# Rebalancing the softplus stage of the mixer between the Scalar and Vector engines for the last token group, and reordering the Vector work ahead of the scan

A Trainium2 kernel in raw Bass, reviewed for correctness before it was run.

## The reference

~~~python
import numpy as np
import jax
import jax.numpy as jnp
def _softmax(x, axis=-1):
    return jax.nn.softmax(x, axis=axis)
def _gelu(x):
    return jax.nn.gelu(x, approximate=True)
def _silu(x):
    return jax.nn.silu(x)
def _sigmoid(x):
    return jax.nn.sigmoid(x)
def _layernorm(x, axis=-1, eps=1e-05):
    m = jnp.mean(x, axis=axis, keepdims=True)
    v = jnp.var(x, axis=axis, keepdims=True)
    return (x - m) / jnp.sqrt(v + eps)
def _scatter_add(tgt, idx, src, axis=0):
    return tgt.at[idx].add(src)
def _segment_sum(src, seg, n):
    return jax.ops.segment_sum(src, seg, n)
kernel_name = 'mk_hybrid_d1_jaxref_r8_b96e72'
def setup_inputs(seed: int=0):
    np.random.seed(seed)
    _w = jnp.asarray
    def _L0_attn_a_setup():
        import jax, jax.numpy as jnp
        import numpy as np
        D_MODEL = 128
        SCALE = float(np.sqrt(D_MODEL))
        key = jax.random.key(seed)
        k1, k2, k3 = jax.random.split(key, 3)
        input_data = jax.random.normal(k1, (4, 256, D_MODEL), dtype=jnp.float32)
        qk = jax.random.normal(k2, (D_MODEL, D_MODEL), dtype=jnp.float32) / SCALE
        ov = jax.random.normal(k3, (D_MODEL, D_MODEL), dtype=jnp.float32) / SCALE
        return {'input_data': input_data, 'qk': qk, 'ov': ov}
    _L0_attn_a_in = _L0_attn_a_setup()
    def _L0_attn_b_setup():
        import jax, jax.numpy as jnp
        import numpy as np
        EPS = 1e-05
        def layernorm(x, g, b):
            m = x.mean(-1, keepdims=True)
            v = x.var(-1, keepdims=True)
            return (x - m) / jnp.sqrt(v + EPS) * g + b
        def mamba(x, w_in, w_conv, b_conv, w_xproj, w_dt, b_dt, A_log, Dp, w_out):
            B, L, _ = x.shape
            d_inner, d_conv = w_conv.shape
            dt_rank = w_dt.shape[0]
            N = A_log.shape[1]
            xz = x @ w_in
            xm, z = jnp.split(xz, 2, axis=-1)
            xc = xm.transpose(0, 2, 1)
            xc = jax.lax.conv_general_dilated(xc, w_conv[:, None, :], window_strides=(1,), padding=[(d_conv - 1, 0)], feature_group_count=d_inner, dimension_numbers=('NCH', 'OIH', 'NCH'))
            xc = xc + b_conv[None, :, None]
            xm = jax.nn.silu(xc.transpose(0, 2, 1))
            proj = xm @ w_xproj
            dt = proj[..., :dt_rank]
            Bc = proj[..., dt_rank:dt_rank + N]
            Cc = proj[..., dt_rank + N:]
            delta = jax.nn.softplus(dt @ w_dt + b_dt)
            A = -jnp.exp(A_log)
            deltaA = jnp.exp(delta[..., None] * A)
            deltaBu = delta[..., None] * Bc[:, :, None, :] * xm[..., None]
            def step(h, inp):
                a, b, c = inp
                h = a * h + b
                y = (h * c[:, None, :]).sum(-1)
                return (h, y)
            h0 = jnp.zeros((B, d_inner, N), x.dtype)
            _, ys = jax.lax.scan(step, h0, (deltaA.transpose(1, 0, 2, 3), deltaBu.transpose(1, 0, 2, 3), Cc.transpose(1, 0, 2)))
            y = ys.transpose(1, 0, 2) + xm * Dp
            y = y * jax.nn.silu(z)
            return y @ w_out
        key = jax.random.key(seed)
        ks = jax.random.split(key, 8)
        d_model, d_inner, N, d_conv, dt_rank, d_ff = (128, 256, 16, 4, 64, 512)
        B, L = (2, 128)
        s = lambda d: 1.0 / np.sqrt(d)
        return {'x': jax.random.normal(ks[0], (B, L, d_model), jnp.float32), 'ln1_g': jnp.ones((d_model,), jnp.float32), 'ln1_b': jnp.zeros((d_model,), jnp.float32), 'w_in': jax.random.normal(ks[1], (d_model, 2 * d_inner), jnp.float32) * s(d_model), 'w_conv': jax.random.normal(ks[2], (d_inner, d_conv), jnp.float32) * s(d_conv), 'b_conv': jnp.zeros((d_inner,), jnp.float32), 'w_xproj': jax.random.normal(ks[3], (d_inner, dt_rank + 2 * N), jnp.float32) * s(d_inner), 'w_dt': jax.random.normal(ks[4], (dt_rank, d_inner), jnp.float32) * s(dt_rank), 'b_dt': jnp.zeros((d_inner,), jnp.float32), 'A_log': jnp.tile(jnp.log(jnp.arange(1, N + 1, dtype=jnp.float32)), (d_inner, 1)), 'Dp': jnp.ones((d_inner,), jnp.float32), 'w_out': jax.random.normal(ks[5], (d_inner, d_model), jnp.float32) * s(d_inner), 'ln2_g': jnp.ones((d_model,), jnp.float32), 'ln2_b': jnp.zeros((d_model,), jnp.float32), 'w_ff1': jax.random.normal(ks[6], (d_model, d_ff), jnp.float32) * s(d_model), 'b_ff1': jnp.zeros((d_ff,), jnp.float32), 'w_ff2': jax.random.normal(ks[7], (d_ff, d_model), jnp.float32) * s(d_ff), 'b_ff2': jnp.zeros((d_model,), jnp.float32)}
    _L0_attn_b_in = _L0_attn_b_setup()
    def _L0_ffn_setup():
        import jax, jax.numpy as jnp
        import numpy as np
        key = jax.random.key(seed)
        k0, k1, k2, k3 = jax.random.split(key, 4)
        B, S, D, F, E = (8, 256, 128, 256, 8)
        x = jax.random.normal(k0, (B, S, D), dtype=jnp.float32)
        Wg = jax.random.normal(k1, (D, E), dtype=jnp.float32) * 0.02
        W1 = jax.random.normal(k2, (E, D, F), dtype=jnp.float32) * 0.02
        W2 = jax.random.normal(k3, (E, F, D), dtype=jnp.float32) * 0.02
        return {'x': x, 'Wg': Wg, 'W1': W1, 'W2': W2}
    _L0_ffn_in = _L0_ffn_setup()
    _d = {'L0_attn_a_input_data': _L0_attn_a_in['input_data'], 'L0_attn_a_qk': _L0_attn_a_in['qk'], 'L0_attn_a_ov': _L0_attn_a_in['ov'], 'L0_attn_b_ln1_g': _L0_attn_b_in['ln1_g'], 'L0_attn_b_ln1_b': _L0_attn_b_in['ln1_b'], 'L0_attn_b_w_in': _L0_attn_b_in['w_in'], 'L0_attn_b_w_conv': _L0_attn_b_in['w_conv'], 'L0_attn_b_b_conv': _L0_attn_b_in['b_conv'], 'L0_attn_b_w_xproj': _L0_attn_b_in['w_xproj'], 'L0_attn_b_w_dt': _L0_attn_b_in['w_dt'], 'L0_attn_b_b_dt': _L0_attn_b_in['b_dt'], 'L0_attn_b_A_log': _L0_attn_b_in['A_log'], 'L0_attn_b_Dp': _L0_attn_b_in['Dp'], 'L0_attn_b_w_out': _L0_attn_b_in['w_out'], 'L0_attn_b_ln2_g': _L0_attn_b_in['ln2_g'], 'L0_attn_b_ln2_b': _L0_attn_b_in['ln2_b'], 'L0_attn_b_w_ff1': _L0_attn_b_in['w_ff1'], 'L0_attn_b_b_ff1': _L0_attn_b_in['b_ff1'], 'L0_attn_b_w_ff2': _L0_attn_b_in['w_ff2'], 'L0_attn_b_b_ff2': _L0_attn_b_in['b_ff2'], 'L0_ffn_Wg': _L0_ffn_in['Wg'], 'L0_ffn_W1': _L0_ffn_in['W1'], 'L0_ffn_W2': _L0_ffn_in['W2']}
    _x0 = _d['L0_attn_a_input_data']
    _d['L0_attn_a_input_data'] = jax.random.normal(jax.random.fold_in(jax.random.key(seed), 1), (16, 256, 128), dtype=_x0.dtype)
    del _x0
    return _d
def reference(L0_attn_a_input_data, L0_attn_a_qk, L0_attn_a_ov, L0_attn_b_ln1_g, L0_attn_b_ln1_b, L0_attn_b_w_in, L0_attn_b_w_conv, L0_attn_b_b_conv, L0_attn_b_w_xproj, L0_attn_b_w_dt, L0_attn_b_b_dt, L0_attn_b_A_log, L0_attn_b_Dp, L0_attn_b_w_out, L0_attn_b_ln2_g, L0_attn_b_ln2_b, L0_attn_b_w_ff1, L0_attn_b_b_ff1, L0_attn_b_w_ff2, L0_attn_b_b_ff2, L0_ffn_Wg, L0_ffn_W1, L0_ffn_W2):
    def _L0_attn_a_ref(input_data, qk, ov):
        import jax, jax.numpy as jnp
        import numpy as np
        D_MODEL = 128
        SCALE = float(np.sqrt(D_MODEL))
        S = input_data.shape[1]
        scores = jnp.einsum('bsd,de,bte->bst', input_data, qk, input_data) / SCALE
        causal = jnp.tril(jnp.ones((S, S), dtype=bool))
        scores = jnp.where(causal, scores, -jnp.inf)
        attn = jax.nn.softmax(scores, axis=-1)
        return jnp.einsum('bst,btd,de->bse', attn, input_data, ov)
    def _L0_attn_b_ref(x, ln1_g, ln1_b, w_in, w_conv, b_conv, w_xproj, w_dt, b_dt, A_log, Dp, w_out, ln2_g, ln2_b, w_ff1, b_ff1, w_ff2, b_ff2):
        import jax, jax.numpy as jnp
        import numpy as np
        EPS = 1e-05
        def layernorm(x, g, b):
            m = x.mean(-1, keepdims=True)
            v = x.var(-1, keepdims=True)
            return (x - m) / jnp.sqrt(v + EPS) * g + b
        def mamba(x, w_in, w_conv, b_conv, w_xproj, w_dt, b_dt, A_log, Dp, w_out):
            B, L, _ = x.shape
            d_inner, d_conv = w_conv.shape
            dt_rank = w_dt.shape[0]
            N = A_log.shape[1]
            xz = x @ w_in
            xm, z = jnp.split(xz, 2, axis=-1)
            xc = xm.transpose(0, 2, 1)
            xc = jax.lax.conv_general_dilated(xc, w_conv[:, None, :], window_strides=(1,), padding=[(d_conv - 1, 0)], feature_group_count=d_inner, dimension_numbers=('NCH', 'OIH', 'NCH'))
            xc = xc + b_conv[None, :, None]
            xm = jax.nn.silu(xc.transpose(0, 2, 1))
            proj = xm @ w_xproj
            dt = proj[..., :dt_rank]
            Bc = proj[..., dt_rank:dt_rank + N]
            Cc = proj[..., dt_rank + N:]
            delta = jax.nn.softplus(dt @ w_dt + b_dt)
            A = -jnp.exp(A_log)
            deltaA = jnp.exp(delta[..., None] * A)
            deltaBu = delta[..., None] * Bc[:, :, None, :] * xm[..., None]
            def step(h, inp):
                a, b, c = inp
                h = a * h + b
                y = (h * c[:, None, :]).sum(-1)
                return (h, y)
            h0 = jnp.zeros((B, d_inner, N), x.dtype)
            _, ys = jax.lax.scan(step, h0, (deltaA.transpose(1, 0, 2, 3), deltaBu.transpose(1, 0, 2, 3), Cc.transpose(1, 0, 2)))
            y = ys.transpose(1, 0, 2) + xm * Dp
            y = y * jax.nn.silu(z)
            return y @ w_out
        x = x + mamba(layernorm(x, ln1_g, ln1_b), w_in, w_conv, b_conv, w_xproj, w_dt, b_dt, A_log, Dp, w_out)
        h = layernorm(x, ln2_g, ln2_b)
        h = jax.nn.gelu(h @ w_ff1 + b_ff1) @ w_ff2 + b_ff2
        return x + h
    def _L0_ffn_ref(x, Wg, W1, W2):
        import jax, jax.numpy as jnp
        import numpy as np
        B, S, D = x.shape
        E = Wg.shape[1]
        T = B * S
        cap = max(1, T // E)
        xt = x.reshape(T, D)
        logits = xt @ Wg
        probs = jax.nn.softmax(logits, axis=-1)
        pT = probs.T
        _, top_idx = jax.lax.top_k(pT, cap)
        sel = jnp.zeros((E, T), dtype=bool).at[jnp.arange(E)[:, None], top_idx].set(True)
        masked = jnp.where(sel, pT, -jnp.inf)
        assigned = sel.any(axis=0)
        tok2exp = jnp.where(assigned, jnp.argmax(masked, axis=0), jnp.argmax(pT, axis=0))
        weights = jnp.take_along_axis(probs, tok2exp[:, None], axis=1)[:, 0]
        out = jnp.zeros_like(xt)
        for e in range(E):
            gate = jnp.where(tok2exp == e, weights, 0.0)
            h = jax.nn.gelu(xt @ W1[e], approximate=False) @ W2[e]
            out = out + gate[:, None] * h
        return out.reshape(B, S, D)
    x = L0_attn_a_input_data
    x = x + _L0_attn_a_ref(_layernorm(x, axis=-1), L0_attn_a_qk, L0_attn_a_ov)
    x = x + _L0_ffn_ref(_layernorm(x, axis=-1), L0_ffn_Wg, L0_ffn_W1, L0_ffn_W2)
    x = x + _L0_attn_b_ref(_layernorm(x, axis=-1), L0_attn_b_ln1_g, L0_attn_b_ln1_b, L0_attn_b_w_in, L0_attn_b_w_conv, L0_attn_b_b_conv, L0_attn_b_w_xproj, L0_attn_b_w_dt, L0_attn_b_b_dt, L0_attn_b_A_log, L0_attn_b_Dp, L0_attn_b_w_out, L0_attn_b_ln2_g, L0_attn_b_ln2_b, L0_attn_b_w_ff1, L0_attn_b_b_ff1, L0_attn_b_w_ff2, L0_attn_b_b_ff2)
    x = x + _L0_ffn_ref(_layernorm(x, axis=-1), L0_ffn_Wg, L0_ffn_W1, L0_ffn_W2)
    return x
_drawn_inputs = setup_inputs
def setup_inputs(seed=0):
    import zlib
    import numpy as np
    out = dict(_drawn_inputs(seed))
    spreads = {'L0_attn_b_ln1_g': (1.0, 0.2),
     'L0_attn_b_ln1_b': (0.0, 0.1),
     'L0_attn_b_b_conv': (0.0, 0.1),
     'L0_attn_b_b_dt': (0.0, 0.517),
     'L0_attn_b_Dp': (1.0, 0.2),
     'L0_attn_b_ln2_g': (1.0, 0.2),
     'L0_attn_b_ln2_b': (0.0, 0.1),
     'L0_attn_b_b_ff1': (0.0, 0.292),
     'L0_attn_b_b_ff2': (0.0, 0.1)}
    factors = {'L0_ffn_Wg': 6.723, 'L0_ffn_W1': 6.362, 'L0_ffn_W2': 6.316}
    for name, (base, spread) in spreads.items():
        noise = np.random.default_rng([zlib.crc32(name.encode()), seed]).standard_normal(out[name].shape)
        drawn = base * np.exp(spread * noise) if base else spread * noise
        out[name] = jnp.asarray(drawn.astype(out[name].dtype))
    for name, factor in factors.items():
        out[name] = (out[name] * factor).astype(out[name].dtype)
    return out
~~~

## The kernel before

This version passed the check below.

Parts that the change does not touch are left out, as marked.

~~~python
from contextlib import ExitStack
import concourse.bass as bass
from concourse import mybir
P = 128
ALU = mybir.AluOpType
ACT = mybir.ActivationFunctionType
AX = mybir.AxisListType.X
F32 = mybir.dt.float32
BF16 = mybir.dt.bfloat16
I32 = mybir.dt.int32
EPS = 1e-5
MASKED = -1e30
DIGITS = 15
class Chain:
    def __init__(self, eng, sem):
        self.eng, self.sem = eng, sem
        self.base, self.i, self.per, self.trips, self.k = 0, None, 0, 0, 0
    def loop(self, i, per, trips):
        self.base += self.k
        self.i, self.per, self.trips, self.k = i, per, trips, 0
    def end(self):
        assert self.k == self.per, (self.k, self.per)
        self.base += self.per * self.trips
        self.i, self.k = None, 0
    def step(self, ins):
        ins.then_inc(self.sem, 1)
        self.k += 1
    def wait(self):
        at = self.base + self.k
        self.eng.wait_ge(self.sem, at if self.i is None else self.i * self.per + at)
    def link(self, ins):
        self.step(ins)
        self.wait()
def hybrid_kernel(nc, x_in, qk, ov, ln1_g, ln1_b, w_in, w_conv, b_conv, w_xproj, w_dt, b_dt, A_log, Dp, w_out,
                  ln2_g, ln2_b, w_ff1, b_ff1, w_ff2, b_ff2, Wg, W1, W2, out, normed_rows, routed_out):
    B, S, D = x_in.shape
    T = B * S
    NT = T // P
    E = Wg.shape[1]
    F = W1.shape[2]
    FC = F // P
    CAP = max(1, T // E)
    RT = (T + E * (P - 1)) // P
    DI, TAPS = w_conv.shape
    NB = DI // P
    N = A_log.shape[1]
    R = w_dt.shape[0]
    FF = w_ff1.shape[1]
    FFC = FF // P
    G = 512
    NG = T // G
    GT = G // P
    GB = G // S
    PAD = TAPS - 1
    SP_ = S + PAD
    PR = R + 2 * N
    R8 = 8
    WIDE = 96
    LOW = 6
    assert NT * E == 256 and RT % 6 == 3 and FF == 2 * DI and TAPS == GT and S == 2 * P
    with ExitStack() as ctx:
        def sb(name, shape, dt=F32):
            return ctx.enter_context(nc.sbuf_tensor(name, shape, dt))
        def sem(name):
            return ctx.enter_context(nc.semaphore(name))
        bank = [ctx.enter_context(nc.psum_tensor(f"bank{k}", [P, 512], F32)) for k in range(4)]
        decay_ps = ctx.enter_context(nc.psum_tensor("decay_ps", [P, 2, NB, G], F32))
        bank += [decay_ps[:, s, b, :] for s in range(2) for b in range(NB)]
        bank = [b[:, :] for b in bank]
        X = sb("X", [P, NT, D])
# ... lines 71 to 78 left out
        XN = r_zs[:, 0, :].rearrange("p (j d) -> p j d", j=NT)
# ... lines 80 to 84 left out
        Y = r_zs[:, 1, :].rearrange("p (j d) -> p j d", j=NT)
        XA = r_delta[:, 0, :].rearrange("p (j d) -> p j d", j=NT)
# ... lines 87 to 95 left out
        bff2_low = early[0:3, 2432:2432 + D]
        work = sb("work", [P, max(6144, 2048 + B * SP_)])
        def carve(at, *shape):
            n = 1
# ... lines 100 to 140 left out
        proj = carve(0, 2, G)
        pos_part = [carve(4096, NB, G), carve(2048, NB, G)]
        ln_part = [carve(5120, NB, G), carve(3072, NB, G)]
        xaT = carve(2048, B, SP_)
        h = carve(0, 4, NB, G)
        decay = carve(4096, 2, NB, G)
        hT = carve(2048, FFC, G)
        xs_d = carve(4096, GT, P)
# ... lines 149 to 201 left out
        B_T = sb("B_T", [P, NT, N])
# ... lines 203 to 208 left out
        wdt_s = sb("wdt_s", [R, DI])
        bdt_s = sb("bdt_s", [P, NB])
        Aneg = sb("Aneg", [P, NB, N])
        Dp_s = sb("Dp_s", [P, NB])
# ... lines 213 to 296 left out
        m_raw_ps = sem("m_raw_ps")
        m_raw = sem("m_raw")
        m_abs = sem("m_abs")
        m_relu = sem("m_relu")
        m_soft = sem("m_soft")
        m_delta = sem("m_delta")
        m_du = sem("m_du")
        c_zero = sem("c_zero")
        c_uT_ps = sem("c_uT_ps")
        c_uT = sem("c_uT")
# ... lines 307 to 337 left out
        STEPS = NG * N
# ... lines 339 to 344 left out
        def apart(eng, semaphore, value):
            eng.wait_ge(semaphore, value)
            eng.sem_inc(s_passed, 1)
        block = ctx.enter_context(nc.Block())
        N_WEIGHTS = 17
        X1_BANK = (3, 1)
        UNFOLDED = NG - 3
        X0_BANK = {NG - 3: 6, NG - 2: 2, NG - 1: 7}
        SUM_LAG = 3
        DU_TURNS = (8, 10, 12, 14)
        OUT_BANK = 4
        TOKEN_BANK = (0, 2)
        LOGIT_BANK = 4
        HIDDEN_BANK = (2, 6, 7, 1)
        BEHIND = 3
        Y_LAG = 2
        Y_TURNS = (4, 6)
        GATES = (4, 6)
        FIRST = 1
        ATT_LOOP = (B - 4) // 2
        @block.sync
        def _(sp):
# ... lines 367 to 381 left out
            with nc.allow_non_contiguous_dma(reason="small weights"):
# ... lines 383 to 391 left out
                ld(wdt_s[:, :], w_dt)
                ld(bdt_s[:, :], b_dt.rearrange("(b p) -> p b", p=P))
                ld(Aneg[:, :, :], A_log.rearrange("(b p) n -> p b n", p=P))
                ld(Dp_s[:, :], Dp.rearrange("(b p) -> p b", p=P))
# ... lines 396 to 401 left out
            def routed_tiles(f):
                def store(i):
                    sp.wait_ge(f.y, i + 2)
                    sp.dma_start(rows(routed_out, i), ry).then_inc(f.stored, 16)
                sp.sem_inc(f.stored, 16)
                with sp.Fori(0, RT // 3) as i:
                    store(i)
# ... lines 409 to 434 left out
        def _(pool):
# ... lines 436 to 446 left out
            ch.link(pool.affine_select(out=mask[:, P:S], in_=mask[:, P:S], compare_op=ALU.is_ge, fill=MASKED, base=0,
                                       pattern=[[-1, P]], channel_multiplier=1))
            pool.sem_inc(s_first_const, 1)
            ch.step(pool.memset(not_before_b[:, :], -1.0))
            ch.step(pool.memset(resets[:, :, :], 1.0))
# ... lines 452 to 474 left out
            ch.step(pool.affine_select(out=blocks, in_=blocks, compare_op=ALU.is_ge, fill=0.0, base=0,
                                       pattern=[[-pairs, P // pairs], [0, pairs]], channel_multiplier=1))
            ch.wait()
            ch.step(pool.affine_select(out=blocks, in_=blocks, compare_op=ALU.is_ge, fill=0.0, base=pairs - 1,
                                       pattern=[[pairs, P // pairs], [0, pairs]], channel_multiplier=-1))
            ch.wait()
            pool.sem_inc(s_const, 1)
            pool.wait_ge(s_router, 32)
            half = D * E // 2
# ... lines 484 to 507 left out
            pool.wait_ge(m_delta, NG - 1)
            pool.wait_ge(m_relu, NG)
            pool.wait_ge(m_soft, NG)
            pool.tensor_tensor(delta[:, :, last_soft], pos_part[parts], ln_part[parts], ALU.add).then_inc(m_delta, 1)
            pool.wait_ge(m_delta, NG)
            pool.wait_ge(m_du, NG - 1)
# ... lines 514 to 522 left out
            ch.link(pool.memset(resets[:, :, 0:1], 0.0))
            pool.sem_inc(s_const, 1)
            pool.wait_ge(d_x, 1)
            slot_tables()
            routed(ffn[1])
        @block.scalar
        def _(act):
            ch = Chain(act, a_chain)
            A = nc.scalar.activation
            act.preload_act_table(ACT.Exp)
            def attend(n, c=0):
                s = (n + c) % 2 if isinstance(n, int) else c % 2
                def has(k):
                    return not isinstance(n, int) or 0 <= n + c + k < B
# ... lines 537 to 539 left out
                if has(0):
                    act.wait_ge(a_max, (n * 2) + (2 * c + 2))
                    A(pr_a[:, s, 0:P], sc_a[:, s, 0:P], ACT.Exp, scale=-1.0, bias=nmax[:, s, 0:1],
                      accum_out=psum_e[:, s, 0:1])
                    A(pr_a[:, s, P:P + S], sc_a[:, s, P:P + S], ACT.Exp, scale=-1.0, bias=nmax[:, s, 1:2],
                      accum_out=psum_e[:, s, 1:2]).then_inc(a_exp, 1)
                if has(1):
# ... lines 547 to 577 left out
            def route_ffn(f):
                act.wait_ge(f.shifted, 1)
                A(pe, pe, ACT.Exp).then_inc(f.exps, 1)
                for j in range(NT):
                    last = A(XN[:, j, :], X[:, j, :], ACT.Identity, scale=rs[:, j:j + 1], bias=nmr[:, j:j + 1])
                last.then_inc(f.turn.xs, 1)
                act.wait_ge(f.hot_tile, 1)
                A(tile_ids[:, 0], hot_tile, ACT.Copy, scale=rows_p[:, 0:1]).then_inc(f.tile_ids, 1)
                act.preload_act_table(ACT.Gelu)
                def tiles(i):
                    for s in range(3):
                        act.wait_ge(f.h_ps, i * 3 + (s + 1))
                        A(rhT[:, s], bank[s][:, 0:F], ACT.Gelu).then_inc(f.h, 1)
                with act.Fori(0, RT // 3) as i:
                    tiles(i)
            route_ffn(ffn[0])
            act.wait_ge(s_weights, 16 * (N_WEIGHTS - 1))
            ch.link(A(Aneg[:, :, :], Aneg[:, :, :], ACT.Exp))
            ch.link(A(Aneg[:, :, :], Aneg[:, :, :], ACT.Copy, scale=-1.0))
            act.preload_act_table(ACT.Silu)
            def second_block(g):
                act.wait_ge(m_conv, g + 1 + max(0, g - UNFOLDED))
                A(xm[:, 1, g * G:(g + 1) * G], conv_sum[:, g % 2], ACT.Silu, bias=bconv_s[:, 1:2]).then_inc(m_x1, 1)
                if g >= UNFOLDED:
                    act.wait_ge(m_conv, g + 2 + g - UNFOLDED)
                    A(xm[:, 0, tokens_of(g)], xm[:, 0, tokens_of(g)], ACT.Silu, bias=bconv_s[:, 0:1]).then_inc(m_xc, 1)
            def turned_group(g):
                act.wait_ge(m_turn.ps, g + 1)
                A(xaT[:, g * GB:(g + 1) * GB, PAD:SP_], bank[0].rearrange("p (q t) -> p q t", q=GB), ACT.Identity,
                  scale=g1[:, 0:1], bias=b1[:, 0:1]).then_inc(m_turn.xT, 1)
            def mixer_rows(g):
                act.wait_ge(m_factors, g + 1)
                if g > 1:
                    act.wait_ge(m_turn.ps, g - 1)
                for q in range(GT):
                    j = g * GT + q
                    last = A(xs[:, g % 2, q, :], X[:, j, :], ACT.Identity, scale=rs2[:, j:j + 1],
                             bias=nmr2[:, j:j + 1])
                last.then_inc(m_turn.xs, 1)
            act.wait_ge(s_prepared, 3 + NB)
            mixer_rows(0)
            turned_group(0)
            mixer_rows(1)
            for g in range(NG):
                at = slice(g * G, (g + 1) * G)
                if g < UNFOLDED:
                    turned_group(g + 1)
                    act.wait_ge(m_xc_ps, g + 1)
                    A(xm[:, 0, at], bank[2], ACT.Silu, bias=bconv_s[:, 0:1]).then_inc(m_xc, 1)
                if g > 1:
                    act.wait_ge(m_x1, g - 1)
                act.wait_ge(m_x1_ps, g + 1)
                A(conv_sum[:, g % 2], bank[X1_BANK[g % 2]], ACT.Copy, scale=wconv_s[:, 1, PAD:TAPS]).then_inc(m_taps, 1)
                if g >= UNFOLDED:
                    act.wait_ge(m_xc_ps, g + 1)
                    A(xm[:, 0, at], bank[X0_BANK[g]], ACT.Copy, scale=wconv_s[:, 0, PAD:TAPS]).then_inc(m_taps, 1)
                    if g + 1 < NG:
                        turned_group(g + 1)
                act.wait_ge(m_z_ps, g + 1)
                for b in range(NB):
                    last = A(zs[:, b, at], bank[4 + b], ACT.Silu)
                last.then_inc(m_z, 1)
                if g + 2 < NG:
                    mixer_rows(g + 2)
                if g > 0:
                    second_block(g - 1)
            def folded(g):
                s = g % 2
                if g > 1:
                    act.wait_ge(m_delta, g - 1)
                act.wait_ge(m_raw_ps, g + 1)
                A(ln_part[s][:, 1], bank[5 + 2 * s], ACT.Abs, bias=bdt_s[:, 1:2]).then_inc(m_abs, 1)
                ch.step(A(ln_part[s][:, 0], bank[4 + 2 * s], ACT.Abs, bias=bdt_s[:, 0:1]))
                A(pos_part[s][:, 0], bank[4 + 2 * s], ACT.Relu, bias=bdt_s[:, 0:1]).then_inc(m_raw, 1)
            def softened(g):
                s = g % 2
                act.wait_ge(m_abs, g + 1)
                ch.wait()
                ch.link(A(ln_part[s], ln_part[s], ACT.Exp, scale=-1.0))
                A(ln_part[s], ln_part[s], ACT.Ln, bias=one_c[:, 0:1]).then_inc(m_soft, 1)
            def turned_du(g, k):
                act.wait_ge(c_uT_ps, g * GT + (k + 1))
                if k == GT - 1:
                    if g > 1:
                        act.wait_ge(c_dBu, (g - 1) * N)
                    A(dBuT[g % 2][:, k, :], bank[3][:, 0:DI], ACT.Copy).then_inc(c_uT, 1)
                else:
                    A(duT[:, g % 2, k], bank[3][:, 0:DI], ACT.Copy).then_inc(c_uT, 1)
            def turned_y(g):
                act.wait_ge(c_y, (g + 1) * N)
                if g > 0:
                    act.wait_ge(c_yd, NB * g)
                A(yT[g][:, 0:2], bank[0].rearrange("p (k d) -> p k d", k=2), ACT.Copy)
                A(yT[g][:, 2:4], bank[1].rearrange("p (k d) -> p k d", k=2), ACT.Copy).then_inc(c_yT, 1)
            def scaled(m):
                g, n = m // N, m % N
                if m > 1:
                    act.wait_ge(c_dBu, m - 1)
                if n == 0:
                    act.wait_ge(c_uT, g * GT + GT - 1)
                for k in range(GT - 1):
                    last = A(dBuT[m % 2][:, k, :], duT[:, g % 2, k], ACT.Copy, scale=B_T[:, g * GT + k, n:n + 1])
                last.then_inc(c_scaled, 1)
            folded(0)
            second_block(NG - 1)
            act.preload_act_table_set("natural_log_exp_and_others")
            softened(0)
            def decayed(m):
                g, n = m // N, m % N
                if m > 1:
                    act.wait_ge(c_h, m - 1)
                if m == N:
                    act.wait_ge(m_delta, NG)
                for b in range(NB):
                    d = delta[:, b, tokens_of(g)].rearrange("p (q t) -> p q t", q=GB)[:, :, 1:S]
                    o = decay[:, m % 2, b, :].rearrange("p (q t) -> p q t", q=GB)[:, :, 1:S]
                    last = A(o, d, ACT.Exp, scale=Aneg[:, b, n:n + 1])
                last.then_inc(c_decay, 1)
            for g in range(1, NG):
                folded(g)
                softened(g)
                if g >= NG - GT:
                    if g < NG - 1:
                        turned_du(0, g - (NG - GT))
                if g == NG - 2:
                    act.wait_ge(m_bt, 1)
                    scaled(0)
                    act.wait_ge(m_delta, NG - 1)
                    act.wait_ge(c_zero, 1)
                    decayed(0)
            turned_du(0, GT - 1)
            act.wait_ge(m_bt, NG)
            for m in range(STEPS):
                g, n = m // N, m % N
                if m > 0:
                    decayed(m)
                if m + 1 < STEPS:
                    scaled(m + 1)
                if g + 1 < NG and n in DU_TURNS:
# ... lines 717 to 723 left out
            def mixed_rows(g):
                act.wait_ge(d_factors, g + 1)
                for q in range(GT):
                    at = slot(g, 0) + q
                    last = A(xs_d[:, q, :], XA[:, g * GT + q, :], ACT.Identity, scale=rs2[:, at:at + 1],
                             bias=nmr2[:, at:at + 1])
                last.then_inc(d_turn.xs, 1)
            def mixed_turned(g):
                act.wait_ge(d_turn.ps, g + 1)
                A(xsT_d, bank[5], ACT.Identity, scale=g2[:, 0:1], bias=b2[:, 0:1]).then_inc(d_turn.xT, 1)
            def hidden(g):
                for c in range(FFC):
                    act.wait_ge(d_h_ps, g * FFC + (c + 1))
                    A(hT[:, c], bank[HIDDEN_BANK[c]], ACT.Gelu_apprx_tanh, bias=bff1_s[:, c:c + 1]).then_inc(d_h, 1)
            def tokens_turned(g):
                act.wait_ge(f.turn.ps, g + 1)
# ... lines 740 to 763 left out
        def _(dve):
            V = nc.vector
# ... lines 766 to 797 left out
            quarter_stats(0)
            ch.wait()
            norm_factors(slice(0, NT // 4), NT // 4)
            dve.wait_ge(s_first_const, 1)
            def attend(n, c=0):
                s = (n + c) % 2 if isinstance(n, int) else c % 2
                r = 1 - s
                def has(k):
# ... lines 806 to 833 left out
            for n in range(-3, FIRST):
                attend(n)
                if n < 0:
                    quarter_stats(n + 4)
            ch.wait()
            norm_factors(slice(NT // 4, NT), NT * 3 // 4)
            with dve.Fori(0, ATT_LOOP) as i:
# ... lines 841 to 844 left out
            for n in range(FIRST + 2 * ATT_LOOP, B + 1):
                attend(n)
            ch.wait()
            norm_factors(slice(0, NT), NT)
            dve.wait_ge(s_const, 1)
            def route_ffn(f, n):
                logits = logits_s
                dve.wait_ge(f.logits_s, NG)
                ch.link(V.tensor_reduce(tl, by_tile(logits), AX, ALU.max))
                ch.link(V.tensor_tensor(pe, logits, over_experts(tl), ALU.subtract))
                V.tensor_tensor(pe, pe, over_experts(rs), ALU.mult).then_inc(f.shifted, 1)
# ... lines 856 to 865 left out
                for k in range(DIGITS):
                    shift = 2 * (DIGITS - 1 - k)
                    unit, finer = float(1 << shift), shift - 2
                    with nc.allow_low_precision(reason="counts up to 256 are exact"):
# ... lines 870 to 872 left out
                        last.then_inc(f.flags, 1)
                    top = cand if shift >= LOW else low
                    if shift > 0 and shift != LOW:
                        ch.step(V.scalar_tensor_tensor(out=base[:, :], in0=below[:, :], scalar=float(1 << finer),
                                                       in1=three(top[:, 0:1]), op0=ALU.mult, op1=ALU.add))
                    else:
                        ch.step(V.tensor_scalar(least[:, :], top[:, 0:1], -unit, None, ALU.add))
                    dve.wait_ge(f.counts, k + 1)
                    ch.link(V.tensor_scalar(enough[:, :], bank[3][:, 0:3], CAP - 0.5, 0.0, ALU.is_ge, ALU.add,
                                            accum_out=digit[:, :]))
                    if shift > LOW:
                        ch.link(V.scalar_tensor_tensor(out=cand[:, :], in0=three(digit[:, :]), scalar=unit,
                                                       in1=base[:, :], op0=ALU.mult, op1=ALU.add))
                    else:
                        if shift == LOW:
                            ch.link(V.scalar_tensor_tensor(out=high[:, :], in0=digit[:, :], scalar=unit,
                                                           in1=least[:, :], op0=ALU.mult, op1=ALU.add))
                        elif shift > 0:
                            ch.link(V.scalar_tensor_tensor(out=low[:, :], in0=three(digit[:, :]), scalar=unit,
                                                           in1=base[:, :], op0=ALU.mult, op1=ALU.add))
                        else:
                            ch.link(V.tensor_tensor(low[:, 0:1], digit[:, :], least[:, :], ALU.add))
                        if shift > 0:
# ... lines 896 to 918 left out
                with nc.allow_low_precision(reason="whole numbers"):
                    ch.link(V.tensor_reduce(tl_b, by_tile(sel), AX, ALU.max))
                ch.link(V.tensor_tensor(sel, sel, over_experts(tl_b), ALU.subtract))
                ch.link(V.scalar_tensor_tensor(out=fA, in0=sel, scalar=2.0, in1=prob, op0=ALU.mult, op1=ALU.add))
                ch.link(V.tensor_reduce(gate[:, :], by_tile(fA), AX, ALU.max))
                ch.link(V.tensor_tensor(fB, fA, over_experts(gate[:, :]), ALU.is_equal))
                ch.link(V.tensor_tensor(fB, fB, em8[:, :, :], ALU.mult))
# ... lines 926 to 990 left out
            def gathered_group(f, g):
                dve.wait_ge(f.gathered[g], 16 * GT)
                for j in range(g * GT, (g + 1) * GT):
                    ch.step(V.scalar_tensor_tensor(out=X[:, j, :], in0=Y[:, j, :], scalar=gate[:, j:j + 1],
                                                   in1=X[:, j, :], op0=ALU.mult, op1=ALU.add))
                ch.wait()
            route_ffn(ffn[0], 0)
            dve.wait_ge(s_weights, 16 * (N_WEIGHTS - 1))
            dve.wait_ge(s_conv_ps, 1)
            V.tensor_tensor(wfold[:, :, 0:P], col(win_s[:, 0:P]).broadcast_to([P, TAPS, P]),
                            bank[6].rearrange("p (k c) -> p k c", k=TAPS), ALU.mult).then_inc(s_prepared, 1)
            for b in range(NB):
                V.tensor_scalar(diagD[:, b, :], ident[:, :], Dp_s[:, b:b + 1], None, ALU.mult).then_inc(
                    s_prepared, 1)
            ch.link(V.memset(xaT[:, :, 0:PAD], 0.0))
            dve.sem_inc(s_prepared, 1)
            ch.link(V.tensor_copy(bff2_hi, bff2_s))
            ch.step(V.tensor_scalar(bff2_parts[:, :], bff2_hi, ident[0:3, 0:1], None, ALU.mult))
            ch.link(V.tensor_tensor(bff2_rest, bff2_s, bff2_hi, ALU.subtract))
            ch.link(V.tensor_copy(bff2_mid, bff2_rest))
            ch.step(V.scalar_tensor_tensor(out=bff2_parts[:, :], in0=bff2_mid, scalar=ident[0:3, 1:2],
                                           in1=bff2_parts[:, :], op0=ALU.mult, op1=ALU.add))
            ch.link(V.tensor_tensor(bff2_low, bff2_rest, bff2_mid, ALU.subtract))
            V.scalar_tensor_tensor(out=bff2_parts[:, :], in0=bff2_low, scalar=ident[0:3, 2:3],
                                   in1=bff2_parts[:, :], op0=ALU.mult, op1=ALU.add).then_inc(s_prepared, 1)
            def joined(g):
                gathered_group(ffn[0], g)
                for j in range(g * GT, (g + 1) * GT):
                    ch.step(tile_stats(X, j))
                ch.wait()
            def factors(g, n):
                norm_factors(slice(g * GT, (g + n) * GT), n * GT, slice(0, 2))
                dve.sem_inc(m_factors, n)
            def taps_of(acc, raw, b):
                acc = acc.rearrange("p (q t) -> p q t", q=GB)
                raw = raw.rearrange("p (q t) -> p q t", q=GB)
                for k in range(PAD - 1, -1, -1):
                    late = PAD - k
                    last = V.scalar_tensor_tensor(out=acc[:, :, late:S], in0=raw[:, :, 0:S - late],
                                                  scalar=wconv_s[:, b, k:k + 1], in1=acc[:, :, late:S], op0=ALU.mult,
                                                  op1=ALU.add)
                    if k:
                        ch.link(last)
                return last
            def later_taps(g):
                dve.wait_ge(m_taps, g + 1 + max(0, g - UNFOLDED))
                taps_of(conv_sum[:, g % 2], bank[X1_BANK[g % 2]], 1).then_inc(m_conv, 1)
                if g >= UNFOLDED:
                    dve.wait_ge(m_taps, g + 2 + g - UNFOLDED)
                    taps_of(xm[:, 0, tokens_of(g)], bank[X0_BANK[g]], 0).then_inc(m_conv, 1)
            for g in range(2):
                joined(g)
                factors(g, 1)
            for g in range(2, NG, 2):
                if g > 2:
                    later_taps(g - 4)
                joined(g)
                joined(g + 1)
                factors(g, 2)
                if g > 2:
                    later_taps(g - 3)
            for g in range(NG - 4, NG - 1):
                later_taps(g)
            def projected(g):
                dve.wait_ge(m_dt_ps, g + 1)
                if g > 1:
                    dve.wait_ge(m_raw_ps, g - 1)
                    dve.wait_ge(m_bt_ps, g - 1)
                    dve.wait_ge(s_c_rows[g % 2], 16 * (g // 2))
                V.tensor_copy(proj[0:PR, g % 2], bank[g % 2][0:PR, :]).then_inc(m_dt, 1)
            def second_relu(g):
                s = g % 2
                dve.wait_ge(m_abs, g + 1)
                V.tensor_scalar(pos_part[s][:, 1], bank[5 + 2 * s], bdt_s[:, 1:2], 0.0, ALU.add,
                                ALU.max).then_inc(m_relu, 1)
            def kept_b(g):
                dve.wait_ge(m_bt_ps, g + 1)
                V.tensor_copy(B_T[:, g * GT:(g + 1) * GT, :],
                              bank[2][:, 0:GT * PR].rearrange("p (q r) -> p q r", r=PR)[:, :, R:R + N]).then_inc(
                                  m_bt, 1)
            def soft(g):
                at = tokens_of(g)
                dve.wait_ge(m_relu, g + 1)
                dve.wait_ge(m_soft, g + 1)
                V.tensor_tensor(delta[:, :, at], pos_part[g % 2], ln_part[g % 2], ALU.add).then_inc(m_delta, 1)
                dve.wait_ge(m_delta, g + 1)
                V.tensor_tensor(du[:, :, at], delta[:, :, at], xm[:, :, at], ALU.mult).then_inc(m_du, 1)
            projected(0)
            later_taps(NG - 1)
            projected(1)
            for g in range(1, NG):
                second_relu(g - 1)
                kept_b(g - 1)
                if g + 1 < NG:
                    projected(g + 1)
                soft(g - 1)
            V.memset(decay[:, :, :, 0:G:S], 0.0).then_inc(c_zero, 1)
            def scaled_last(m):
                g, n = m // N, m % N
                if m == 0:
                    dve.wait_ge(m_bt_ps, NG + 1)
                V.tensor_scalar(diagB[:, m % 2], bank[2][:, 0:P],
                                B_T[:, g * GT + GT - 1, n:n + 1], None, ALU.mult).then_inc(c_scaled_last, 1)
            def scan(m):
                dve.wait_ge(c_dBu, m + 1)
                dve.wait_ge(c_decay, m + 1)
                if m > 3:
                    dve.wait_ge(c_y, m - 3)
                elif m == 2:
                    dve.wait_ge(m_delta, NG)
                V.tensor_tensor_scan(h[:, m % 4].rearrange("p b t -> p (b t)"),
                                     decay[:, m % 2].rearrange("p b t -> p (b t)"),
                                     decay_ps[:, m % 2].rearrange("p b t -> p (b t)"), 0.0, ALU.mult,
                                     ALU.add).then_inc(c_h, 1)
            def gated(g, b):
                dve.wait_ge(c_yd, NB * g + (b + 1))
                V.tensor_tensor(xm[:, b, tokens_of(g)], bank[3], zs[:, b, tokens_of(g)], ALU.mult).then_inc(c_gated, 1)
            second_relu(NG - 1)
            kept_b(NG - 1)
            ch.step(V.tensor_scalar(gate[:, :], rs, 1.0, None, ALU.add))
            dve.wait_ge(m_bt, NG)
            for m in range(2):
                scaled_last(m)
            for s in range(2):
                dve.wait_ge(s_c_rows[s], 16 * NG // 2)
            for m in range(STEPS):
                g, n = m // N, m % N
                scan(m)
                if m + 2 < STEPS:
                    scaled_last(m + 2)
                if g > 0 and n in GATES:
                    gated(g - 1, GATES.index(n))
            f = ffn[1]
            def mixed(g):
                dve.wait_ge(p_out_ps, g + 1)
                for q in range(GT):
                    j = g * GT + q
                    ch.step(V.scalar_tensor_tensor(out=XA[:, j, :], in0=X[:, j, :], scalar=rs[:, j:j + 1],
                                                   in1=bank[OUT_BANK][:, q * P:(q + 1) * P], op0=ALU.mult,
                                                   op1=ALU.add))
                for q in range(GT):
                    j = g * GT + q
                    last = V.scalar_tensor_tensor(out=X[:, j, :], in0=X[:, j, :], scalar=gate[:, j:j + 1],
                                                  in1=bank[OUT_BANK][:, q * P:(q + 1) * P], op0=ALU.mult,
                                                  op1=ALU.add)
                last.then_inc(p_xa, 1)
                ch.wait()
                for q in range(GT):
                    ch.step(V.bn_stats(stats[:, slot(g, 0) + q, :], XA[:, g * GT + q, :]))
            def factors_of(i):
                a = slot(i, 0 if i < NG else 1)
                b = slot(i, 1 if i >= BEHIND else 0) + GT
                if 1 < i < NG + 2:
                    dve.wait_ge(d_turn.xs, i - 1)
                ch.wait()
                norm_factors(slice(a, b), b - a, slice(1, 2))
                dve.sem_inc(d_factors, 1)
                if i >= BEHIND:
                    at, tiles = slot(i, 1), slice((i - BEHIND) * GT, (i - BEHIND + 1) * GT)
                    ch.step(V.tensor_copy(rs[:, tiles], rs2[:, at:at + GT]))
                    ch.step(V.tensor_copy(nmr[:, tiles], nmr2[:, at:at + GT]))
            def finished(g):
                dve.wait_ge(d_y_ps, g + 1)
                dve.wait_ge(p_xa, g + 1)
                for q in range(GT):
                    j = g * GT + q
                    last = V.scalar_tensor_tensor(out=X[:, j, :], in0=X[:, j, :], scalar=nmr[:, j:j + 1],
                                                  in1=bank[0][:, q * P:(q + 1) * P], op0=ALU.add, op1=ALU.add)
                last.then_inc(d_x, 1)
                dve.wait_ge(d_x, g + 1)
                for q in range(GT):
                    ch.step(V.bn_stats(stats[:, slot(g + BEHIND, 1) + q, :], X[:, g * GT + q, :]))
            mixed(0)
            factors_of(0)
            mixed(1)
            gated(NG - 1, 0)
            factors_of(1)
            mixed(2)
            factors_of(2)
            gated(NG - 1, 1)
            for g in range(1, NG + 1):
                finished(g - 1)
                if g + 2 < NG:
                    mixed(g + 2)
                factors_of(g + 2)
            ch.wait()
            route_ffn(ffn[1], 1)
            for g in range(NG):
                gathered_group(ffn[1], g)
                dve.sem_inc(ffn[1].added, 1)
        @block.tensor
        def _(pe_):
            mm, tr = nc.tensor.matmul, nc.tensor.transpose
            pe_.wait_ge(s_first_const, 1)
            pe_.wait_ge(s_attn_w, 32)
            pe_.sem_inc(a_fin, 2)
            def turned_scores(n, c=0):
                r = 1 - (n + c) % 2 if isinstance(n, int) else 1 - c % 2
                pe_.wait_ge(a_exp, n + c)
                for k in range(3):
                    last = tr(bank[1][:, k * P:(k + 1) * P], pr_a[:, r, k * P:(k + 1) * P], ident[:, :])
                last.then_inc(a_pT_ps, 1)
            def weighted(n, c=0):
                r = 1 - (n + c) % 2 if isinstance(n, int) else 1 - c % 2
                pe_.wait_ge(a_pT, n + c)
                pe_.wait_ge(a_fin, n + c)
# ... lines 1197 to 1200 left out
            def attend(n, c=0):
                s = (n + c) % 2 if isinstance(n, int) else c % 2
                r = 1 - s
                def has(k):
# ... lines 1205 to 1268 left out
            def route_ffn(f, n):
# ... lines 1270 to 1299 left out
                pe_.wait_ge(s_experts[n], 16 * (1 + FC))
                pe_.sem_inc(f.y, 1)
                def turned_tiles(m, u):
                    pe_.wait_ge(f.loaded[u], m * 48 + 48)
# ... lines 1304 to 1342 left out
            def turned_group(turn, g):
# ... lines 1344 to 1348 left out
                last.then_inc(turn.ps, 1)
            pe_.sem_inc(m_xc, 1)
            pe_.sem_inc(m_z, 1)
            def project(g):
                pe_.wait_ge(m_x1, g + 1)
# ... lines 1354 to 1387 left out
            for g in range(NG):
                in_proj(g)
            pe_.sem_inc(m_raw, 2)
            def to_raw(g):
                if g == 0:
                    pe_.wait_ge(m_z, NG + 1)
                pe_.wait_ge(m_dt, g + 1)
                pe_.wait_ge(m_raw, g + 1)
                if g > 1:
                    pe_.wait_ge(m_relu, g - 1)
                for b in range(NB):
                    last = mm(bank[4 + g % 2 * 2 + b], wdt_s[:, b * P:(b + 1) * P], proj[0:R, g % 2], start=True,
# ... lines 1400 to 1418 left out
            def turned_dBu(m):
                pe_.wait_ge(c_scaled, m + 1)
                pe_.wait_ge(c_scaled_last, m + 1)
                if m > 1:
                    pe_.wait_ge(c_h, m - 1)
                else:
                    pe_.wait_ge(m_raw, NG + 1 + m)
                    pe_.wait_ge(m_relu, NG - 1 + m)
                g = m // N
                for k in range(GT - 1):
# ... lines 1429 to 1449 left out
            def y_of(g, b):
                pe_.wait_ge(c_yT, g + 1)
                if b == 0:
                    pe_.wait_ge(c_uT, GT * min(g + 2, NG))
                else:
                    pe_.wait_ge(c_gated, NB * g + b)
                mm(bank[3], diagD[:, b, :], xm[:, b, tokens_of(g)], start=True, stop=False, skip_group_check=True)
# ... lines 1457 to 1460 left out
            def out_proj(g):
                pe_.wait_ge(c_gated, NB * (g + 1))
                if g > 0:
                    pe_.wait_ge(p_xa, g)
                else:
                    pe_.wait_ge(c_h, STEPS - 1)
                if g > 3:
# ... lines 1468 to 1562 left out
_INS = ["L0_attn_a_input_data", "L0_attn_a_qk", "L0_attn_a_ov", "L0_attn_b_ln1_g", "L0_attn_b_ln1_b",
# ... lines 1564 to 1567 left out
def kernel(**inputs):
# ... lines 1569 to 1574 left out
    for name in _INS:
        a = _np.ascontiguousarray(inputs[name])
        arrays[f"in_{name}"] = a
        args.append(nc.dram_tensor(f"in_{name}", a.shape, _mybir.dt.from_np(a.dtype), kind="ExternalInput").ap())
# ... lines 1579 to 1581 left out
    args.append(nc.dram_tensor("out_0", shape, _mybir.dt.float32, kind="ExternalOutput").ap())
    for name, n in (("normed_rows", tokens), ("routed_out", rows)):
        args.append(nc.dram_tensor(name, (n, shape[2]), _mybir.dt.float32, kind="Internal").ap())
# ... lines 1585 to 1588 left out
~~~

## The change

The change shortens the path from the last softplus group to the selective scan. For the last group, ScalarE drops one Relu and signals `m_raw` once its Abs reads are done, while VectorE computes both halves of the positive part. VectorE also clears the first decay column of each sequence and copies the last group's B rows earlier. `second_relu(NG - 1)` now sits between the two `scaled_last` calls, so the first scan step's inputs are ready sooner.

~~~diff
--- before.py
+++ after.py
@@ -647,9 +647,13 @@
                     act.wait_ge(m_delta, g - 1)
                 act.wait_ge(m_raw_ps, g + 1)
                 A(ln_part[s][:, 1], bank[5 + 2 * s], ACT.Abs, bias=bdt_s[:, 1:2]).then_inc(m_abs, 1)
                 ch.step(A(ln_part[s][:, 0], bank[4 + 2 * s], ACT.Abs, bias=bdt_s[:, 0:1]))
-                A(pos_part[s][:, 0], bank[4 + 2 * s], ACT.Relu, bias=bdt_s[:, 0:1]).then_inc(m_raw, 1)
+                if g < NG - 1:
+                    A(pos_part[s][:, 0], bank[4 + 2 * s], ACT.Relu, bias=bdt_s[:, 0:1]).then_inc(m_raw, 1)
+                else:
+                    ch.wait()
+                    act.sem_inc(m_raw, 1)
             def softened(g):
                 s = g % 2
                 act.wait_ge(m_abs, g + 1)
                 ch.wait()
@@ -1060,10 +1064,13 @@
                 V.tensor_copy(proj[0:PR, g % 2], bank[g % 2][0:PR, :]).then_inc(m_dt, 1)
             def second_relu(g):
                 s = g % 2
                 dve.wait_ge(m_abs, g + 1)
-                V.tensor_scalar(pos_part[s][:, 1], bank[5 + 2 * s], bdt_s[:, 1:2], 0.0, ALU.add,
-                                ALU.max).then_inc(m_relu, 1)
+                last = V.tensor_scalar(pos_part[s][:, 1], bank[5 + 2 * s], bdt_s[:, 1:2], 0.0, ALU.add, ALU.max)
+                if g == NG - 1:
+                    dve.wait_ge(m_raw, 2 + NG)
+                    last = V.tensor_scalar(pos_part[s][:, 0], bank[4 + 2 * s], bdt_s[:, 0:1], 0.0, ALU.add, ALU.max)
+                last.then_inc(m_relu, 1)
             def kept_b(g):
                 dve.wait_ge(m_bt_ps, g + 1)
                 V.tensor_copy(B_T[:, g * GT:(g + 1) * GT, :],
                               bank[2][:, 0:GT * PR].rearrange("p (q r) -> p q r", r=PR)[:, :, R:R + N]).then_inc(
@@ -1082,10 +1089,12 @@
                 second_relu(g - 1)
                 kept_b(g - 1)
                 if g + 1 < NG:
                     projected(g + 1)
+                else:
+                    V.memset(decay[:, :, :, 0:G:S], 0.0).then_inc(c_zero, 1)
+                    kept_b(g)
                 soft(g - 1)
-            V.memset(decay[:, :, :, 0:G:S], 0.0).then_inc(c_zero, 1)
             def scaled_last(m):
                 g, n = m // N, m % N
                 if m == 0:
                     dve.wait_ge(m_bt_ps, NG + 1)
@@ -1104,14 +1113,13 @@
                                      ALU.add).then_inc(c_h, 1)
             def gated(g, b):
                 dve.wait_ge(c_yd, NB * g + (b + 1))
                 V.tensor_tensor(xm[:, b, tokens_of(g)], bank[3], zs[:, b, tokens_of(g)], ALU.mult).then_inc(c_gated, 1)
-            second_relu(NG - 1)
-            kept_b(NG - 1)
             ch.step(V.tensor_scalar(gate[:, :], rs, 1.0, None, ALU.add))
             dve.wait_ge(m_bt, NG)
-            for m in range(2):
-                scaled_last(m)
+            scaled_last(0)
+            second_relu(NG - 1)
+            scaled_last(1)
             for s in range(2):
                 dve.wait_ge(s_c_rows[s], 16 * NG // 2)
             for m in range(STEPS):
                 g, n = m // N, m % N
~~~

## The check

The check is the build for the chip, then a run in the instruction-level simulator with its race detector on. The run must end, and the outputs must be finite and agree with the reference within bounds. The ways it can end:

A. it passes
B. a data race: two accesses to the same memory (SBUF, PSUM or DRAM) that nothing orders, a PSUM bank conflict among them
C. a semaphore race: a wait that different increments can meet, or an increment or clear that is not ordered with a wait and can change what the wait sees
D. deadlock or hang: instructions wait on each other for ever, whether the build finds the cycle, the simulator stops, or the run times out
E. NaN or inf turns up in an output or on the way
F. wrong values: finite, but they differ from the reference by more than the check allows
G. a read of memory that was never written or still holds another tile's data, or an access out of bounds
H. the build refuses the kernel: no space, an operand or instruction that the hardware rules do not allow, or a check of the builder such as low-precision accumulation
I. the chip stops the program with an error

## The review, before the run

Sizes: T = 4096, G = 512, NG = 8, S = 256, NB = 2, N = 16.

**Semaphore `m_raw`.** PE adds 2 at the start and ACT adds one per group. The last one now comes from `ch.wait()` followed by `act.sem_inc(m_raw, 1)`, so the total is still 10. The new `dve.wait_ge(m_raw, 2 + NG)` needs all ten increments, so it cannot be met early. The wait in `to_raw(g)` for `g + 1` is unaffected. Safe.

**Banks 6 and 7 for group 7.** ACT reads bank 7 (Abs, `m_abs`) and bank 6 (Abs, chain wait, `m_raw`). DVE reads bank 7 after `m_abs` >= 8 and bank 6 after `m_raw` >= 10, so the two engines do not meet in a bank. `turned_dBu(1)` overwrites these banks after `m_raw` >= 10 and `m_relu` >= 8. The eighth `m_relu` increment is now on the second `tensor_scalar`, after both DVE reads. Safe.

**`pos_part[1][:, 0]`.** DVE writes it for group 7. Its last reader was `soft(5)`, earlier on the same engine. Pool's final add waits for `m_relu` >= 8. `h[2]` covers the same bytes, and `scan(2)` waits for `m_delta` >= 8. Safe.

**Deadlock.**
- `kept_b(7)` now precedes `soft(6)`. It needs PE's B transpose of group 7, which depends on `projected(7)`, issued one trip earlier, and on bank 2 being free after `kept_b(6)`.
- `to_raw(7)` needs `m_raw` >= 8 and `m_relu` >= 6, both available by then.
- ACT's `decayed(0)` needs `m_delta` >= 7 and `c_zero`, and both still arrive.
- `folded(7)` follows that and feeds `second_relu(7)`.
- `turned_dBu(0)` needs only `m_relu` >= 7, so placing `second_relu(7)` after `scaled_last(0)` closes no cycle in the visible code.

**The moved memset; this place deserves the least trust.** The buffers are carved from one `work` tensor:
- `decay = carve(4096, 2, NB, G)` covers 4096 to 6144.
- `pos_part[0] = carve(4096, NB, G)` covers 4096 to 5120.
- `ln_part[0] = carve(5120, NB, G)` covers 5120 to 6144.

So `decay[:, 0]` is `pos_part[0]` and `decay[:, 1]` is `ln_part[0]`. Group 6 is even and uses both.

Before the change the memset stood after the loop. It followed `soft(6)`, which waits for `m_relu` >= 7 and `m_soft` >= 7 and is the last reader of those buffers. Now, in trip g = 7, DVE runs `second_relu(6)`, `kept_b(6)`, then `V.memset(decay[:, :, :, 0:G:S], 0.0)`, then `kept_b(7)`, and only then `soft(6)`. The memset writes columns 0 and 256 of every block of `pos_part[0]` and `ln_part[0]` while group 6 is live there.

Nothing visible orders it against ACT. The nearest DVE waits are `m_abs` >= 7, which covers only the Abs into `ln_part[0][:, 1]`, and `m_bt_ps` >= 7, which comes from PE. PE's visible wait in `to_raw(7)` reaches only `folded(5)`. The following ACT accesses are therefore unordered with the memset at the same addresses:
- the Abs into `ln_part[0][:, 0]`;
- the Relu into `pos_part[0][:, 0]`;
- the in-place Exp and Ln of `softened(6)`.

`m_soft` >= 7 is awaited only inside `soft(6)`, after the memset.

Either timing also gives wrong numbers. If the memset lands last, `soft(6)` reads zeros, so delta and du at the first token of sequences 12 and 13 are lost. If ACT lands last, the decay columns keep softplus parts. `decayed` writes only `1:S`, so they are never cleared, and state leaks across sequence and block boundaries in every scan. The values stay finite, and the race detector should report the overlap before any output comparison.

**Other checks.** `kept_b(7)` writes its own B_T slice. Operand rules, shapes and dtypes match existing instructions. No new uninitialised read appears.

Chances: A 3%, B 87%, C 1%, D 2%, E 1%, F 5%, G 0.5%, H 0.4%, I 0.1%.

Forecast: B

## The result

The version failed with a data race.

~~~text
RaceCondition: Single-core race (core 0)
WRITE(work) without proper synchronization with prior op WRITE(work) which is Activation instruction #288, but this WRITE is only synchronized with Activation instructions through #287.
Prior Instruction I-1712 : ACT Activation out=[dt.float32@work_set+5120:[[6192, 128], [1, 512]]] in=[dt.float32@decay_ps_set:[[2048, 128], [1, 512]], dt.float32@bdt_s_set:[[2, 128], [1, 1]], 1, 0] func=ActivationFunctionType.Abs  update:S[a_chain]++1
Current Instruction I-4123 : DVE Memset out=[dt.float32@work_set+4096:[[6192, 128], [256, 8]]] mode=Const constant=0  update:S[c_zero]++1
~~~

## The repair

A later version passed the same check. Against the failing version:

~~~diff
--- before.py
+++ after.py
@@ -1075,29 +1075,30 @@
                 V.tensor_copy(B_T[:, g * GT:(g + 1) * GT, :],
                               bank[2][:, 0:GT * PR].rearrange("p (q r) -> p q r", r=PR)[:, :, R:R + N]).then_inc(
                                   m_bt, 1)
             def soft(g):
                 at = tokens_of(g)
                 dve.wait_ge(m_relu, g + 1)
                 dve.wait_ge(m_soft, g + 1)
                 V.tensor_tensor(delta[:, :, at], pos_part[g % 2], ln_part[g % 2], ALU.add).then_inc(m_delta, 1)
                 dve.wait_ge(m_delta, g + 1)
+                if g == NG - 2:
+                    V.memset(decay[:, :, :, 0:G:S], 0.0).then_inc(c_zero, 1)
                 V.tensor_tensor(du[:, :, at], delta[:, :, at], xm[:, :, at], ALU.mult).then_inc(m_du, 1)
             projected(0)
             later_taps(NG - 1)
             projected(1)
             for g in range(1, NG):
                 second_relu(g - 1)
                 kept_b(g - 1)
                 if g + 1 < NG:
                     projected(g + 1)
                 else:
-                    V.memset(decay[:, :, :, 0:G:S], 0.0).then_inc(c_zero, 1)
                     kept_b(g)
                 soft(g - 1)
             def scaled_last(m):
                 g, n = m // N, m % N
                 if m == 0:
                     dve.wait_ge(m_bt_ps, NG + 1)
                 V.tensor_scalar(diagB[:, m % 2], bank[2][:, 0:P],
                                 B_T[:, g * GT + GT - 1, n:n + 1], None, ALU.mult).then_inc(c_scaled_last, 1)
             def scan(m):
~~~

## Which parts matter

Each of these was run through the same check:

- only the part of the repair at lines 1084 to 1084 (from `V.tensor_tensor(du[:, :, at], delta[:, :, at], xm[:, :, at], ALU.mult)`) of the failing version: failed with a data race, as before
- only the part of the repair at lines 1094 to 1094 (from `V.memset(decay[:, :, :, 0:G:S], 0.0).then_inc(c_zero, 1)`) of the failing version: deadlocked ("DeadlockException: Deadlock detected! / simulate(): machine quiescent with 18 timeline(s) still parked — deadlock: /   core 0 I-122: parked on SemWait { wait: SyncWait { sync_type: semaphore, id: 240, ant_name: Some("c_hC"), wait_mode: sem_ge_imm, wait_value: Some(1), wait_reg: None }, receive_overhead_ns: 0 }")

## Why

The fault is the new place of `V.memset(decay[:, :, :, 0:G:S], 0.0).then_inc(c_zero, 1)`. It now stands before `soft(g - 1)` in the last trip of the Vector loop.

`decay = carve(4096, 2, NB, G)` covers 4096 to 6143 of `work`. `pos_part[0]` is carved at 4096 and `ln_part[0]` at 5120, each 1024 long. So `decay[:, 0]` is `pos_part[0]` and `decay[:, 1]` is `ln_part[0]`. Even groups use these buffers, and group 6 is the last of them.

In trip g = 7, VectorE runs `second_relu(6)`, `kept_b(6)`, the memset, `kept_b(7)` and then `soft(6)`. Up to the memset, its only wait that reaches ScalarE's work on group 6 is `dve.wait_ge(m_abs, g + 1)` in `second_relu(6)`, that is `m_abs` >= 7. ScalarE puts that increment on the Abs into `ln_part[s][:, 1]`. Its next instruction is `ch.step(A(ln_part[s][:, 0], bank[4 + 2 * s], ACT.Abs, bias=bdt_s[:, 0:1]))`.

The message fits this exactly. Its prior instruction is an Abs from the start of `decay_ps`, which is bank 4, so s = 0. It writes 512 columns from 5120 and increments `a_chain`. VectorE is synchronised "only ... through #287", and this Abs is #288, one later.

It belongs to group 6, because VectorE's earlier `soft(4)` had already waited for `m_soft` >= 5. The memset writes eight columns, 4096 + 256k. Those for k = 4 and 5, 5120 and 5376, lie inside the Abs output.

The same missing order leaves group 6's Relu into `pos_part[0][:, 0]` and the Exp and Ln in `ln_part[0]` open. The tool printed one pair only.

Before the change the memset followed the whole loop. `soft(6)` had then waited for `m_soft` >= 7 and, after its own add, for `m_delta` >= 7.

The repair places the memset inside `soft`, under `if g == NG - 2:`, after `dve.wait_ge(m_delta, g + 1)`:
- `m_soft` >= 7 sits on the Ln, ScalarE's last write of group 6 in these buffers.
- `m_delta` >= 7 says that VectorE's own add has finished reading both.

That is a real order, so the repair cures the fault. It adds no cycle, because ScalarE's `act.wait_ge(c_zero, 1)` comes after `softened(6)`, and the memset needs nothing from ScalarE later than that.

The runs of parts show that both halves are needed:
- With the memset added in `soft` but the early one kept, the race stays, because the early write is still there.
- With only the early memset deleted, no shown line increments `c_zero`, and the run deadlocks.

By the code of the deadlocked version, ScalarE's trip g = 6 stops at `act.wait_ge(c_zero, 1)`, which stands before `decayed(0)` and before `folded(7)`. VectorE's `second_relu(7)` comes after the loop and `scaled_last(0)`, and waits for `m_abs` >= 8, which `folded(7)` would give. VectorE therefore waits for ScalarE, and ScalarE waits for an increment that no longer exists. The excerpt names a waiter on `c_hC`, whose code is not shown; it is most likely downstream.

The moved Relu, the `m_raw` signal, the earlier `kept_b(7)` and the order of the `scaled_last` calls all stay in the passing version. They have nothing to do with the fault.

The runs do not settle which values would come out wrong, since the detector stopped the program first.

## On a chip

Yes, it can do harm: the engines run in parallel and are ordered only by semaphores, as the Trainium skill's page "Trainium Architecture — The Big Picture" states. By the code, the memset can wipe first-token values before `soft(6)` adds them, and ScalarE can overwrite it in the columns that it writes. Where ScalarE overwrites it, a first decay column can stay nonzero, since `decayed` writes only `1:S`; no chip run is shown.

## The review in hindsight

The review was right in both cause and letter. The deciding step was to take the carve offsets as addresses: "`decay[:, 0]` is `pos_part[0]` and `decay[:, 1]` is `ln_part[0]`". It then asked which wait before the moved memset reaches ScalarE's writes of group 6.

Its answer, "`m_abs` >= 7, which covers only the Abs into `ln_part[0][:, 1]`", is the #287 against #288 boundary that the tool reported. The first unordered access on its list, the Abs into `ln_part[0][:, 0]`, is the reported instruction.

One small gap is in the consequences. "Either timing" considers the memset landing last or ScalarE landing last. It leaves out the memset falling between the Abs and the Exp, where a cleared column would go through Exp and Ln and come out as ln 2. It also leaves out `pos_part[0][:, 1]`, which VectorE's own `second_relu(6)` writes before the memset, so that those columns are cleared whatever ScalarE's timing. That does not affect the forecast.

## What to carry to other kernels

When an initialising write is moved earlier, work out which other names share its bytes, and find the last reader and writer of each under the old order. A wait that used to precede the write may have protected it only by position, so list the waits that still stand before it. A semaphore on one of several instructions covers none of the engine's work after that instruction, such as the next write into the same buffer. When the write also carries the increment that another engine awaits, move it; deleting it here deadlocked.
